# A change to a kernel

A Trainium2 kernel in raw Bass. Each change is traced through the code before it is run; then its result is given, and at the end why.

## The inputs

From the reference program:

~~~python
kernel_name = 'mk_gnn_resnorm_d1_gnn_r64_adf00f'
_drawn_inputs = setup_inputs
def setup_inputs(seed: int=0):
    np.random.seed(seed)
    _w = jnp.asarray
    def _rec_inputs():
        import jax
        import jax.numpy as jnp
        _gk = jax.random.key(seed)
        x = -0.0001006 + 1 * jax.random.normal(jax.random.fold_in(_gk, 1), (100000, 96), jnp.float32)
        src = jax.random.randint(jax.random.fold_in(_gk, 2), (50000,), 0, 100000, jnp.int32)
        dst = jnp.minimum((100000 * jax.random.uniform(jax.random.fold_in(_gk, 3), (50000,)) ** 2.0).astype(jnp.int32), 99999)
        _o = jnp.argsort(dst, stable=True)
        src = src[_o]
        dst = dst[_o]
        edge_attr_32 = 0.000196303 + 1.00016 * jax.random.normal(jax.random.fold_in(_gk, 11), (50000, 32), jnp.float32)
        return (x, src, dst, edge_attr_32)
    x, src, dst, edge_attr_32 = _rec_inputs()
    def _L0_gnn_setup():
        import jax, jax.numpy as jnp
        import numpy as np
        N, E = (50000, 12500)
        DIN = DOUT = 96
        DE = 32
        def _egnn_conv(x, src, dst, edge_attr, W_msg, W_edge, W_root, b):
            msg = x[src] @ W_msg + edge_attr @ W_edge
            agg = jax.ops.segment_max(msg, dst, num_segments=x.shape[0])
            agg = jnp.where(jnp.isneginf(agg), 0.0, agg)
            return agg + x @ W_root + b
        key = jax.random.key(seed)
        ks = jax.random.split(key, 10)
        rn = lambda k, sh, sc: jax.random.normal(k, sh, jnp.float32) * sc
        return {'X': rn(ks[0], (N, DIN), 1.0), 'edge_index': jax.random.randint(ks[1], (2, E), 0, N, jnp.int32), 'edge_attr': rn(ks[2], (E, DE), 1.0), 'W1_msg': rn(ks[3], (DIN, DOUT), DIN ** (-0.5)), 'W1_edge': rn(ks[4], (DE, DOUT), DE ** (-0.5)), 'W1_root': rn(ks[5], (DIN, DOUT), DIN ** (-0.5)), 'b1': jnp.zeros((DOUT,), jnp.float32), 'W2_msg': rn(ks[6], (DOUT, DOUT), DOUT ** (-0.5)), 'W2_edge': rn(ks[7], (DE, DOUT), DE ** (-0.5)), 'W2_root': rn(ks[8], (DOUT, DOUT), DOUT ** (-0.5)), 'b2': jnp.zeros((DOUT,), jnp.float32)}
    _L0_gnn_all = _L0_gnn_setup()
    _L0_gnn_in = {k: v for k, v in _L0_gnn_all.items() if k in ('W1_msg', 'W1_edge', 'W1_root', 'b1', 'W2_msg', 'W2_edge', 'W2_root', 'b2')}
    del _L0_gnn_all
    return {'x': x, 'src': src, 'dst': dst, 'edge_attr_32': edge_attr_32, 'L0_gnn_W1_msg': _L0_gnn_in['W1_msg'], 'L0_gnn_W1_edge': _L0_gnn_in['W1_edge'], 'L0_gnn_W1_root': _L0_gnn_in['W1_root'], 'L0_gnn_b1': _L0_gnn_in['b1'], 'L0_gnn_W2_msg': _L0_gnn_in['W2_msg'], 'L0_gnn_W2_edge': _L0_gnn_in['W2_edge'], 'L0_gnn_W2_root': _L0_gnn_in['W2_root'], 'L0_gnn_b2': _L0_gnn_in['b2']}
def setup_inputs(seed=0):
    import zlib
    import numpy as np
    out = dict(_drawn_inputs(seed))
    spreads = {'L0_gnn_b1': (0.0, 0.1), 'L0_gnn_b2': (0.0, 0.1)}
    factors = {}
    for name, (base, spread) in spreads.items():
        noise = np.random.default_rng([zlib.crc32(name.encode()), seed]).standard_normal(out[name].shape)
        drawn = base * np.exp(spread * noise) if base else spread * noise
        out[name] = jnp.asarray(drawn.astype(out[name].dtype))
    for name, factor in factors.items():
        out[name] = (out[name] * factor).astype(out[name].dtype)
    return out
~~~

## The kernel

This version passes the check below. Parts that the changes do not touch are left out, as marked.

~~~python
from contextlib import ExitStack
import concourse.bass as bass
from concourse import mybir
F32 = mybir.dt.float32
BF16 = mybir.dt.bfloat16
I32 = mybir.dt.int32
ALU = mybir.AluOpType
ACT = mybir.ActivationFunctionType
AX_X = mybir.AxisListType.X
P = 128
GROUP = 4
RI = 16
SB = P * RI
SPARE = 2 * SB
SLOPE = 0.01
EPS = 1e-5
BIG = 3.3895313892515355e38
DMA = 16
LAST = 6
META_STEPS = 21
NORM_STEPS = 3
BACK_STEP = 1
SCAN = GROUP * P
def gnn(nc, x, src, dst, edge_attr, weights, out):
    N, D = x.shape
    E, DE = edge_attr.shape
    K = D + DE
    NSB, E_LEFT = divmod(E, SB)
    NBL, N_LEFT = divmod(N, SB)
    EJ = 8
    EP, NP = E_LEFT // EJ, N_LEFT // RI
    assert K == P and EP * EJ == E_LEFT and NP * RI == N_LEFT and EP <= P and NP <= P
    assert NSB % 2 == 0 and NBL == 2 * NSB and NBL % LAST == 0
    HALF = RI // 2
    NG = RI // GROUP
    EG_LEFT = EJ // GROUP
    SB_USES = (NSB // 2 + 1, NSB // 2)
    EDGE_GROUPS = NSB * NG + EG_LEFT
    BLOCKS = NBL + 1
    MP = 125
    MC = E // MP
    assert MP * MC == E
    with ExitStack() as ctx:
        def sb(name, shape, dt):
            return ctx.enter_context(nc.sbuf_tensor(name, shape, dt))
        def psum(name, shape):
            return ctx.enter_context(nc.psum_tensor(name, shape, F32))
        def sem(name):
            return ctx.enter_context(nc.semaphore(name))
        def sems(name, n=2):
            return [sem(f"{name}{i}") for i in range(n)]
        root = [nc.dram_tensor(f"root{i}", (N + SPARE, D), F32, kind="Internal").ap() for i in range(2)]
        rows_to_dram = nc.dram_tensor("scatter_rows", (E,), I32, kind="Internal").ap()
        keep_dram = nc.dram_tensor("keep_row", (E,), BF16, kind="Internal").ap()
        needs_dram = nc.dram_tensor("needs_table", (BLOCKS, 2), I32, kind="Internal").ap()
# ... lines 56 to 64 left out
        src_now = sb("src_now", [P, 2, RI], I32)
        rows_now = sb("rows_now", [P, 2, RI], I32)
        stats = sb("stats", [P, RI, 6], F32)
        small = sb("small", [P, 2, 6, RI], F32)
        slopes = sb("slopes", [P, 1], F32)
        eps = sb("eps", [P, 1], F32)
        first = sb("first", [P, NSB + 1], I32)
        below = sb("below", [P, 2, NSB + 1], F32)
        share = sb("share", [P, 2, NSB + 1], F32)
        bound_i = sb("bound_i", [P, 1], I32)
        bound = sb("bound", [P, 1], F32)
        needs = sb("needs", [P, 2], I32)
        needs_f = sb("needs_f", [P, 2], F32)
        gathered = [shared[:, i * RI * K:(i + 1) * RI * K].rearrange("p (r k) -> p r k", k=K) for i in range(2)]
# ... lines 79 to 90 left out
        def meta(i, dt):
            a = flat[0:MP, meta_at - (i + 1) * MC:meta_at - i * MC]
            return a if dt is F32 else a.bitcast(dt)
        this_dst, next_dst, prev_dst, number = (meta(i, I32) for i in range(4))
# ... lines 95 to 105 left out
        preset, dst_in, meta_step, meta_out = sem("preset"), sem("dst_in"), sem("meta_step"), sem("meta_out")
        numbered, spare_zeroed = sem("numbered"), sem("spare_zeroed")
# ... lines 108 to 111 left out
        src_staged, rows_in, edges_turned = sems("src_staged"), sems("rows_in"), sems("edges_turned")
        attr_in, attr_placed = sem("attr_in"), sem("attr_placed")
        et_full, et_free, et_scaled = sems("et_full", NG - 1), sems("et_free"), sems("et_scaled")
        em_full, em_free = sem("em_full"), sem("em_free")
        keep_in, scan_part, scanned = sem("keep_in"), sem("scan_part"), sem("scanned")
        eb_full, eb_free = sem("eb_full"), sem("eb_free")
        pool_open = sem("pool_open")
        rows_staged = sems("rows_staged")
        staged, scattered = sems("staged"), [sems("scattered_a"), sems("scattered_b")]
        last_in, leaky_done = sems("last_in", 3), sem("leaky_done")
        y_full, y_free = sems("y_full", NG), [sems("y_free_a", NG), sems("y_free_b", NG)]
        vec_step, var_done, dev_done = sem("vec_step"), sem("var_done"), sem("dev_done")
        inverted, scaled = sem("inverted"), sem("scaled")
        out_stored = sems("out_stored")
        def blocks(a, width):
            return a[0:NBL * SB, :].rearrange("(b p r) d -> b p (r d)", p=P, r=width)
        def rows_left(a):
            return a[NBL * SB:N, :].rearrange("(p r) d -> p (r d)", r=RI)
# ... lines 130 to 138 left out
        dst_row = dst.rearrange("(a e) -> a e", a=1)
        LAYER_ROWS = ((NSB // 2 * RI + EJ) * DMA, NSB // 2 * RI * DMA)
        class Slot:
            def __init__(self, layer, it, odd):
                self.layer, self.odd, self.full = layer, odd, it is not None
                self.s = 2 * it + odd if self.full else NSB
                self.half = it if self.full else NSB // 2
                self.use = layer * SB_USES[odd] + self.half
                self.order = layer * (NSB + 1) + self.s
                self.ep, self.ej = (P, RI) if self.full else (EP, EJ)
                self.egroups = NG if self.full else EG_LEFT
                self.cols = self.ep * self.ej
                self.np = P if self.full else NP
                self.nblocks = 2 if self.full else 1
                self.ngroups = NG * self.nblocks
            def block(self, k):
                return 2 * self.s + k
            def block_use(self, k):
                return self.layer * (NSB + (1 if k == 0 else 0)) + self.s
            def ngroup_use(self, j):
                return self.layer * BLOCKS * (NG // 2) + self.block(j // NG) * (NG // 2) + (j % NG) // 2
            def root_use(self, j):
                return self.layer * BLOCKS + self.block(j // NG)
            def egroup_use(self, q):
                return self.layer * (EDGE_GROUPS // 2) + self.s * (NG // 2) + q // 2
            def egroup(self, q):
                return self.layer * EDGE_GROUPS + self.s * NG + q
            def rows(self):
                return self.layer * LAYER_ROWS[self.odd] + (self.half * RI + self.ej) * DMA
            def nodes_turned(self, j):
                if j % NG == NG - 1:
                    return block_turned[j // NG], self.block_use(j // NG) + 1
                return nt_full[j % NG], self.root_use(j) + 1
            def edges_turned(self, q):
                if q == self.egroups - 1:
                    return edges_turned[self.odd], self.use + 1
                return et_full[q], (self.order if q == 0 else self.layer * NSB + self.s) + 1
            def stages(self):
                if self.layer:
                    return SB_USES[self.odd] + (self.half + 1) * DMA
                return self.half + 1
            def scan_parts(self):
                return self.layer * (NSB * (NG - 1) + EG_LEFT - 1) + self.s * (NG - 1)
        def slots(body, eng, layer):
            for odd in range(2):
                body(Slot(layer, 0, odd))
            with eng.Fori(1, NSB // 2) as it:
                for odd in range(2):
                    body(Slot(layer, it, odd))
            body(Slot(layer, None, 0))
        def staggered(body, eng, layer):
            body(None, Slot(layer, 0, 0), None)
            body(Slot(layer, 0, 0), Slot(layer, 0, 1), None)
            body(Slot(layer, 0, 1), Slot(layer, 1, 0), Slot(layer, 0, 0))
            with eng.Fori(1, NSB // 2 - 1) as it:
                body(Slot(layer, it, 0), Slot(layer, it, 1), Slot(layer, it - 1, 1))
                body(Slot(layer, it, 1), Slot(layer, it + 1, 0), Slot(layer, it, 0))
            end = NSB // 2 - 1
            body(Slot(layer, end, 0), Slot(layer, end, 1), Slot(layer, end - 1, 1))
            body(Slot(layer, end, 1), Slot(layer, None, 0), Slot(layer, end, 0))
            body(Slot(layer, None, 0), None, Slot(layer, end, 1))
            body(None, None, Slot(layer, None, 0))
        def counts(t, n, back):
            groups = t.egroups if t else 0, n.ngroups if n else 0, back.egroups if back else 0
            return *groups, max(groups[0] + 1, groups[1] + 1, (BACK_STEP if t else 0) + groups[2])
        def stage(eng, t, copy):
            if isinstance(t.s, int) and t.s == 0:
                eng.wait_ge(block_turned[0], (t.layer + 1) * (NSB + 1))
                eng.wait_ge(block_turned[1], (t.layer + 1) * NSB)
            eng.wait_ge(eb_free, t.egroup(t.egroups))
            eng.wait_ge(scattered[t.layer][t.odd], t.half * RI * DMA)
            tiles = bass.ds(t.s * RI, t.ej)
            to, of = nodes_in[0:t.ep, t.odd, 0:t.ej * D], hold[0:t.ep, tiles, :].rearrange("p r d -> p (r d)")
            copy(to, of).then_inc(staged[t.odd], DMA if t.layer else 1)
        def root_to_sbuf(eng, t, j):
            bank, half = j % 2, (j % NG) // 2
            eng.wait_ge(no_full[bank], t.ngroup_use(j) + 1)
            if j % 2 == 0:
                eng.wait_ge(root_stored[half], DMA * t.root_use(j))
            at = slice((j % 2) * GROUP * D, (j % 2 + 1) * GROUP * D)
            to, of = root_out[0:t.np, half, at], no_ps[bank][0:t.np, 0:GROUP * D]
            return lambda copy: copy(to, of).then_inc(no_free[bank], 1)
        class Last:
            def __init__(self, it, k):
                it, k = it + k // LAST, k % LAST
                self.b = LAST * it + k
                self.use2, self.use3 = it * (LAST // 2) + k // 2, it * (LAST // 3) + k // 3
                self.k2, self.k3 = k % 2, k % 3
                self.full = not (isinstance(self.b, int) and self.b == NBL)
                self.n = P if self.full else NP
                self.there = not (isinstance(self.b, int) and self.b >= BLOCKS)
        def last_phase(eng, body):
            for k in range(LAST):
                body(0, k)
            with eng.Fori(1, NBL // LAST - 1) as it:
                for k in range(LAST):
                    body(it, k)
            for k in range(LAST + 1):
                body(NBL // LAST - 1, k)
        block = ctx.enter_context(nc.Block())
        @block.sync
        def _(sp):
            sp.dma_start(src_all[:, 0:NSB * RI].rearrange("p (s r) -> p s r", r=RI), src_full).then_inc(src_in, DMA)
            sp.wait_ge(preset, 1)
            sp.dma_start(src_all[0:EP, NSB * RI:NSB * RI + EJ], src_left).then_inc(src_in, DMA)
            for layer in range(2):
                w_msg, w_e, w_r, bias = weights[4 * layer:4 * layer + 4]
# ... lines 246 to 248 left out
                sp.dma_start(w_root[D:D + 1, layer, :], bias.rearrange("(a d) -> a d", a=1)).then_inc(weights_in, DMA)
            sp.dma_start(this_dst, dst.rearrange("(p c) -> p c", c=MC)).then_inc(dst_in, DMA)
            sp.wait_ge(preset, 3)
            last = (MP - 1) * MC
            sp.dma_start(next_dst[0:MP - 1, :], dst[1:last + 1].rearrange("(p c) -> p c", c=MC)).then_inc(dst_in, DMA)
            sp.dma_start(next_dst[MP - 1:MP, 0:MC - 1], dst_row[:, last + 1:E]).then_inc(dst_in, DMA)
            sp.dma_start(prev_dst[0:1, 1:MC], dst_row[:, 0:MC - 1]).then_inc(dst_in, DMA)
            sp.dma_start(prev_dst[1:MP, :], dst[MC - 1:E - 1].rearrange("(p c) -> p c", c=MC)).then_inc(dst_in, DMA)
            with nc.allow_non_contiguous_dma(reason="the first dst of each superblock"):
                sp.dma_start(first[0:BLOCKS, :], dst_row[:, 0:E:SB].to_broadcast([BLOCKS, NSB + 1])).then_inc(dst_in, DMA)
            sp.wait_ge(zeroed, 1)
            for layer in range(2):
                for i in range(SPARE // SB):
                    to = root[layer][N + i * SB:N + (i + 1) * SB, :].rearrange("(p r) d -> p (r d)", r=RI)
                    sp.dma_start(to, zero_rows).then_inc(spare_zeroed, DMA)
            sp.wait_ge(meta_step, META_STEPS)
            sp.dma_start(rows_to_dram.rearrange("(p c) -> p c", c=MC), target).then_inc(meta_out, DMA)
            sp.dma_start(keep_dram.rearrange("(p c) -> p c", c=MC), keep_all).then_inc(meta_out, DMA)
            sp.dma_start(needs_dram, needs[0:BLOCKS, :]).then_inc(meta_out, DMA)
            def loads(t):
                h = h_of[t.layer]
                for k in range(t.nblocks):
# ... lines 271 to 275 left out
                    if k == 0:
                        sp.wait_ge(attr_placed, t.order)
                        if t.full:
                            sp.dma_start(attr[:], attr_full[t.s]).then_inc(attr_in, DMA)
                        else:
                            sp.dma_start(attr[0:EP, 0:EJ * DE], attr_left).then_inc(attr_in, DMA)
            def load_rows(t):
                if t.layer:
                    stage(sp, t, sp.dma_start)
                sp.wait_ge(scattered[t.layer][t.odd], t.half * RI * DMA)
                if t.full:
                    sp.dma_start(rows_now[:, t.odd, :], to_full[t.s]).then_inc(rows_staged[t.odd], DMA)
                else:
                    sp.dma_start(rows_now[0:EP, t.odd, 0:EJ], to_left).then_inc(rows_staged[t.odd], DMA)
            for layer in range(2):
                slots(loads, sp, layer)
                slots(load_rows, sp, layer)
                if layer == 0:
                    for odd in range(2):
                        sp.wait_ge(scattered[0][odd], LAYER_ROWS[odd])
        @block.gpsimd
        def _(pool):
            nc.gpsimd.memset(ident[:], 0.0).then_inc(numbered, 1)
            pool.wait_ge(numbered, 1)
            nc.gpsimd.affine_select(out=ident[:], in_=ident[:], compare_op=ALU.not_equal, fill=1.0, base=0,
                                    pattern=[[-1, P]], channel_multiplier=1).then_inc(ident_done, 1)
            nc.gpsimd.iota(number, pattern=[[1, MC]], base=0, channel_multiplier=MC).then_inc(numbered, 1)
            nc.gpsimd.iota(bound_i[:], pattern=[[0, 1]], base=SB, channel_multiplier=SB).then_inc(numbered, 1)
            def gather(t):
                pool.wait_ge(src_staged[t.odd], t.layer * SB_USES[0] + t.half + 1)
                pool.wait_ge(edges_turned[t.odd], t.use)
                pool.sem_inc(pool_open, 1)
                for i in range(t.ej):
                    nc.gpsimd.indirect_dma_start(
                        out=gathered[t.odd][0:t.ep, i, 0:D], out_offset=None, in_=h_of[t.layer],
                        in_offset=bass.IndirectOffsetOnAxis(ap=src_now[0:t.ep, t.odd, i:i + 1], axis=0),
                    ).then_inc(rows_in[t.odd], DMA)
            def scatter(t):
                pool.wait_ge(staged[t.odd], t.stages())
                pool.wait_ge(rows_staged[t.odd], DMA * (t.use + 1))
                pool.sem_inc(pool_open, 1)
                for i in range(t.ej):
                    nc.gpsimd.indirect_dma_start(
                        out=root[t.layer],
                        out_offset=bass.IndirectOffsetOnAxis(ap=rows_now[0:t.ep, t.odd, i:i + 1], axis=0),
                        in_=nodes_in[0:t.ep, t.odd, i * D:(i + 1) * D], in_offset=None, compute_op=ALU.add,
                    ).then_inc(scattered[t.layer][t.odd], DMA)
            for layer in range(2):
                slots(gather, pool, layer)
                pool.wait_ge(spare_zeroed, 2 * (SPARE // SB) * DMA)
                for half in range(2):
                    pool.wait_ge(root_stored[half], (layer + 1) * BLOCKS * DMA)
                slots(scatter, pool, layer)
                for odd in range(2):
                    pool.wait_ge(scattered[layer][odd], LAYER_ROWS[odd])
        @block.tensor
        def _(pe):
            pe.wait_ge(ident_done, 1)
            pe.wait_ge(weights_in, 8 * DMA)
            pe.wait_ge(zeroed, 2)
            def turn_nodes(t, j):
                k, g, bank = j // NG, j % NG, j % 2
                if g == 0:
                    pe.wait_ge(block_in[k], DMA * (t.block_use(k) + 1))
                pe.wait_ge(nt_free[bank], t.ngroup_use(j))
                for i in range(GROUP):
                    at = (g * GROUP + i) * D
                    last = nc.tensor.transpose(nt_ps[bank][0:D, i * t.np:(i + 1) * t.np],
                                               nodes_in[0:t.np, k, at:at + D], ident[0:t.np, 0:t.np])
                last.then_inc(t.nodes_turned(j)[0], 1)
            def root_of(t, j):
                bank = j % 2
                pe.wait_ge(nt_free[bank], t.ngroup_use(j) + 1)
                pe.wait_ge(no_free[bank], t.ngroup_use(j))
                for i in range(GROUP):
                    last = nc.tensor.matmul(no_ps[bank][0:t.np, i * D:(i + 1) * D],
                                            nodes_t[0:D + 1, bank, i * t.np:(i + 1) * t.np],
                                            w_root[0:D + 1, t.layer, :], start=True, stop=True)
                last.then_inc(no_full[bank], 1)
            def turn_edges(t, q):
                bank = q % 2
                if q == 0:
                    pe.wait_ge(rows_in[t.odd], t.rows())
                    pe.wait_ge(attr_placed, t.order + 1)
                pe.wait_ge(et_free[bank], t.egroup_use(q))
                for i in range(GROUP):
                    last = nc.tensor.transpose(et_ps[bank][:, i * t.ep:(i + 1) * t.ep],
                                               gathered[t.odd][0:t.ep, q * GROUP + i, :], ident[0:t.ep, 0:t.ep])
                last.then_inc(t.edges_turned(q)[0], 1)
            def messages(t, q):
                bank = q % 2
                pe.wait_ge(et_free[bank], t.egroup_use(q) + 1)
                pe.wait_ge(em_free, t.egroup(q))
                ins = nc.tensor.matmul(em_ps[0:D, 0:GROUP * t.ep], w_edge[:, t.layer, :],
                                       edges_t[:, 0:GROUP * t.ep], start=True, stop=True)
                ins.then_inc(em_full, 1)
            def turn_back(t, q):
                pe.wait_ge(scanned, t.order + 1)
                pe.wait_ge(eb_free, t.egroup(q))
                for i in range(GROUP):
                    cols = msgs[t.odd][0:D, q * GROUP + i:t.cols:t.ej]
                    last = nc.tensor.transpose(eb_ps[0:t.ep, i * D:(i + 1) * D], cols, ident[0:D, 0:D])
                last.then_inc(eb_full, 1)
            def slot(t, n, back):
                egroups, ngroups, bgroups, steps = counts(t, n, back)
# ... lines 381 to 391 left out
                        turn_back(back, j - first_back)
            for layer in range(2):
                staggered(slot, pe, layer)
            pe.wait_ge(eb_free, 2 * EDGE_GROUPS)
            def add(it, k):
                t = Last(it, k)
                pe.wait_ge(leaky_done, t.b + 1)
                for g in range(NG):
                    pe.wait_ge(y_free[t.k2][g], t.use2)
                    cols = slice(g * GROUP * D, (g + 1) * GROUP * D)
                    y = y_ps[t.k2][g][0:t.n, 0:GROUP * D]
                    nc.tensor.matmul(y, ident[0:t.n, 0:t.n], last_x[t.k3][0:t.n, cols], start=True, stop=False)
                    nc.tensor.matmul(y, ident[0:t.n, 0:t.n], last_root[t.k3][0:t.n, cols], start=False,
                                     stop=True).then_inc(y_full[g], 1)
            last_phase(pe, add)
        @block.scalar
        def _(act):
            act.wait_ge(meta_out, 3 * DMA)
            def read_nodes(t, j):
                bank = j % 2
                act.wait_ge(*t.nodes_turned(j))
                act.wait_ge(no_full[bank], t.ngroup_use(j))
                cols = slice(0, GROUP * t.np)
                nc.scalar.activation(nodes_t[0:D, bank, cols], nt_ps[bank][0:D, cols], ACT.Copy,
                                     scale=SLOPE if t.layer else 1.0,
                                     ).then_inc((nt_scaled if t.layer else nt_free)[bank], 1)
            def read_edges(t, q):
                bank = q % 2
                act.wait_ge(*t.edges_turned(q))
                act.wait_ge(em_full, t.egroup(q))
                cols = slice(0, GROUP * t.ep)
                nc.scalar.activation(edges_t[:, cols], et_ps[bank][:, cols], ACT.Copy,
                                     scale=slopes[:, 0:1] if t.layer else 1.0,
                                     ).then_inc((et_scaled if t.layer else et_free)[bank], 1)
            def read_messages(t, q):
                act.wait_ge(em_full, t.egroup(q) + 1)
                if q == 0:
                    act.wait_ge(scanned, t.order)
                    view = keep_full[t.s] if t.full else keep_left
                    act.dma_start(keep[0:D, 0:t.cols], view.to_broadcast([D, t.cols])).then_inc(keep_in, DMA)
                to = msgs[t.odd][0:D, 0:t.cols].rearrange("d (p r) -> d p r", r=t.ej)[:, :, q * GROUP:(q + 1) * GROUP]
                nc.scalar.activation(to, em_ps[0:D, 0:GROUP * t.ep].rearrange("d (i p) -> d p i", i=GROUP),
                                     ACT.Copy).then_inc(em_free, 1)
            def read_root(t, j):
                root_to_sbuf(act, t, j)(nc.scalar.copy)
            def store_root(t, j):
                half = (j % NG) // 2
                act.wait_ge(no_free[0], t.ngroup_use(j - 1) + 1)
                act.wait_ge(no_free[1], t.ngroup_use(j) + 1)
                view = root[t.layer]
                at = slice(half * HALF * D, (half + 1) * HALF * D)
                if t.full:
                    to = blocks(view, RI)[t.block(j // NG)][:, at]
                else:
                    to = rows_left(view)[:, at]
                act.dma_start(to, root_out[0:t.np, half, :]).then_inc(root_stored[half], DMA)
            def slot(t, n, back):
                egroups, ngroups, bgroups, steps = counts(t, n, back)
# ... lines 450 to 460 left out
                            store_root(n, j - 2)
                    if t and j == 1:
                        store_root(t, t.ngroups - 1)
            for layer in range(2):
                staggered(slot, act, layer)
                if layer == 0:
                    slots(lambda t: stage(act, t, nc.scalar.copy), act, layer)
            act.wait_ge(eb_full, 2 * EDGE_GROUPS)
            def load(t, before=None):
                need = [act.value_load(needs_dram[bass.ds(t.b, 1), odd:odd + 1], min_val=1, max_val=LAYER_ROWS[odd])
                        for odd in range(2)]
                if before:
                    act.wait_ge(y_full[NG - 1], before.b + 1)
                for odd in range(2):
                    act.wait_ge(scattered[1][odd], need[odd])
                x_at = blocks(x, RI)[t.b] if t.full else rows_left(x)
                root_at = blocks(root[1], RI)[t.b] if t.full else rows_left(root[1])
                act.dma_start(last_root[t.k3][0:t.n, :], root_at).then_inc(last_in[t.k3], DMA)
                act.dma_start(last_x[t.k3][0:t.n, :], x_at).then_inc(last_in[t.k3], DMA)
            def deviation(t):
                act.wait_ge(var_done, t.b + 1)
                nc.scalar.activation(small[0:t.n, t.k2, 3, :], small[0:t.n, t.k2, 2, :], ACT.Sqrt,
                                     bias=eps[0:t.n, 0:1]).then_inc(dev_done, 1)
            def normalise(t, g):
                for i in range(GROUP):
                    r = g * GROUP + i
                    last = nc.scalar.activation(
                        last_out[t.k2][0:t.n, r * D:(r + 1) * D], y_ps[t.k2][g][0:t.n, i * D:(i + 1) * D],
                        ACT.Identity, bias=small[0:t.n, t.k2, 5, r:r + 1], scale=small[0:t.n, t.k2, 4, r:r + 1])
                last.then_inc(y_free[t.k2][g], 1)
            def finish(it, k):
                t, following, ahead = Last(it, k), Last(it, k + 1), Last(it, k + 4)
                act.wait_ge(scaled, t.b + 1)
                act.wait_ge(out_stored[t.k2], DMA * t.use2)
                for g in range(NG):
                    if g == NG - 1 and following.there:
                        deviation(following)
                    normalise(t, g)
                    if g == 0 and ahead.there:
                        load(ahead, following)
                act.wait_ge(y_free[t.k2][NG - 1], t.use2 + 1)
                out_at = blocks(out, RI)[t.b] if t.full else rows_left(out)
                act.dma_start(out_at, last_out[t.k2][0:t.n, :]).then_inc(out_stored[t.k2], DMA)
            for k in range(3):
                load(Last(0, k))
# ... lines 506 to 508 left out
            for k2 in range(2):
                act.wait_ge(out_stored[k2], DMA * ((BLOCKS + 1 - k2) // 2))
        @block.vector
        def _(dve):
# ... lines 513 to 519 left out
            nc.vector.memset(slopes[D:K, :], 1.0)
            nc.vector.memset(msgs[1][0:D, SB - 1:SB], -BIG).then_inc(zeroed, 1)
            def stage_src(s, odd, before):
                dve.wait_ge(rows_in[odd], before)
                nc.vector.tensor_copy(src_now[:, odd, :], src_all[:, bass.ds(s * RI, RI)]).then_inc(src_staged[odd], 1)
            def link(ins):
                link.n += 1
                ins.then_inc(meta_step, 1)
                dve.wait_ge(meta_step, link.n)
            link.n = 0
            def metadata():
                dve.wait_ge(dst_in, 6 * DMA)
                dve.wait_ge(numbered, 3)
                link(nc.vector.tensor_tensor(same_next, this_dst, next_dst, ALU.is_equal))
                link(nc.vector.tensor_scalar(number, number, SPARE - 1, None, ALU.bitwise_and))
                link(nc.vector.tensor_scalar(spare, number, float(N), None, ALU.add))
                link(nc.vector.tensor_tensor(step, spare, this_dst, ALU.subtract))
                link(nc.vector.tensor_tensor(step, step, same_next, ALU.mult))
                link(nc.vector.tensor_tensor(target, step, this_dst, ALU.add))
                link(nc.vector.tensor_tensor(same_prev, this_dst, prev_dst, ALU.is_equal))
                link(nc.vector.tensor_scalar(same_prev, same_prev, -0.5, 2.0, ALU.add, ALU.mult))
                link(nc.vector.tensor_scalar(keep_all, same_prev, BIG, None, ALU.mult))
                link(nc.vector.tensor_copy(bound[:], bound_i[:]))
                link(nc.vector.memset(share[:], 0.0))
                link(nc.vector.memset(share[:, 0, 0:NSB:2], float(RI * DMA)))
                link(nc.vector.memset(share[:, 1, 1:NSB:2], float(RI * DMA)))
                link(nc.vector.memset(share[:, 0, NSB:NSB + 1], float(EJ * DMA)))
                for odd in range(2):
                    link(nc.vector.tensor_scalar(below[0:BLOCKS, odd, :], first[0:BLOCKS, :], bound[0:BLOCKS, 0:1],
                                                 None, ALU.is_lt))
                    link(nc.vector.tensor_tensor(below[0:BLOCKS, odd, :], below[0:BLOCKS, odd, :],
                                                 share[0:BLOCKS, odd, :], ALU.mult))
                    link(nc.vector.tensor_reduce(needs_f[0:BLOCKS, odd:odd + 1], below[0:BLOCKS, odd, :], AX_X, ALU.add))
                link(nc.vector.tensor_scalar(needs[0:BLOCKS, :], needs_f[0:BLOCKS, :], 1.0, None, ALU.max))
                assert link.n == META_STEPS
            def place_attr(t):
                dve.wait_ge(attr_in, DMA * (t.order + 1))
                dve.wait_ge(edges_turned[t.odd], t.use)
                nc.vector.tensor_copy(gathered[t.odd][0:t.ep, 0:t.ej, D:K],
                                      attr[0:t.ep, 0:t.ej * DE].rearrange("p (r k) -> p r k", k=DE),
                                      ).then_inc(attr_placed, 1)
            def leaky_nodes(t, j):
                bank, cols = j % 2, slice(0, GROUP * t.np)
                dve.wait_ge(nt_scaled[bank], t.ngroup_use(j) - BLOCKS * (NG // 2) + 1)
                nc.vector.tensor_tensor(nodes_t[0:D, bank, cols], nt_ps[bank][0:D, cols], nodes_t[0:D, bank, cols],
                                        ALU.max).then_inc(nt_free[bank], 1)
            def leaky_edges(t, q):
                bank, cols = q % 2, slice(0, GROUP * t.ep)
                dve.wait_ge(et_scaled[bank], t.egroup_use(q) - EDGE_GROUPS // 2 + 1)
                nc.vector.tensor_tensor(edges_t[:, cols], et_ps[bank][:, cols], edges_t[:, cols],
                                        ALU.max).then_inc(et_free[bank], 1)
            def read_root(t, j):
                root_to_sbuf(dve, t, j)(nc.vector.tensor_copy)
# ... lines 573 to 585 left out
            def read_back(t, q):
                dve.wait_ge(eb_full, t.egroup(q) + 1)
                if t.full:
                    to = hold[:, bass.ds(t.s * RI + q * GROUP, GROUP), :]
                else:
                    to = hold[0:EP, NSB * RI + q * GROUP:NSB * RI + (q + 1) * GROUP, :]
                nc.vector.tensor_copy(to, eb_ps[0:t.ep, 0:GROUP * D].rearrange("p (r d) -> p r d", d=D)).then_inc(eb_free, 1)
            def slot(t, n, back):
# ... lines 594 to 598 left out
                for j in range(max(steps, egroups + 1 + scans)):
# ... lines 600 to 612 left out
                    if 0 <= j - egroups - 1 < scans:
                        scan(t, j - egroups - 1)
            dve.wait_ge(src_in, 2 * DMA)
            for layer in range(2):
                if layer == 0:
                    stage_src(0, 0, 0)
                    stage_src(1, 1, 0)
                    metadata()
                    dve.wait_ge(meta_out, 3 * DMA)
                    dve.wait_ge(spare_zeroed, 2 * (SPARE // SB) * DMA)
                else:
                    stage_src(0, 0, LAYER_ROWS[0])
                    stage_src(1, 1, LAYER_ROWS[1])
                staggered(slot, dve, layer)
            def leaky(t):
                dve.wait_ge(last_in[t.k3], 2 * DMA * (t.use3 + 1))
                r = last_root[t.k3][0:t.n, :]
                nc.vector.scalar_tensor_tensor(r, r, SLOPE, r, ALU.mult, ALU.max).then_inc(leaky_done, 1)
            def moments(it, k):
                t, ahead = Last(it, k), Last(it, k + 2)
                mean, diff, var, dev, inv, shift = (small[0:t.n, t.k2, i, :] for i in range(6))
                def step_done(ins, i):
                    ins.then_inc(vec_step, 1)
                    dve.wait_ge(vec_step, t.b * NORM_STEPS + i + 1)
                for g in range(NG):
                    dve.wait_ge(y_full[g], t.b + 1)
                    for i in range(GROUP):
                        last = nc.vector.bn_stats(stats[0:t.n, g * GROUP + i, :],
                                                  y_ps[t.k2][g][0:t.n, i * D:(i + 1) * D])
                step_done(last, 0)
                even, odd = stats[0:t.n, :, 1], stats[0:t.n, :, 4]
                if not (isinstance(t.b, int) and t.b < 2):
                    dve.wait_ge(y_free[t.k2][NG - 1], t.use2)
                nc.vector.tensor_tensor(diff, even, odd, ALU.subtract)
                nc.vector.tensor_tensor(mean, even, odd, ALU.add)
                step_done(nc.vector.tensor_tensor(var, stats[0:t.n, :, 2], stats[0:t.n, :, 5], ALU.add), 1)
                step_done(nc.vector.scalar_tensor_tensor(diff, diff, 0.25, diff, ALU.mult, ALU.mult), 2)
                nc.vector.scalar_tensor_tensor(var, var, 1.0 / D, diff, ALU.mult, ALU.add).then_inc(var_done, 1)
                if ahead.there:
                    leaky(ahead)
                dve.wait_ge(dev_done, t.b + 1)
                nc.vector.reciprocal(inv, dev).then_inc(inverted, 1)
                dve.wait_ge(inverted, t.b + 1)
                nc.vector.scalar_tensor_tensor(shift, mean, -0.5, inv, ALU.mult, ALU.mult).then_inc(scaled, 1)
            dve.wait_ge(eb_free, 2 * EDGE_GROUPS)
            leaky(Last(0, 0))
            leaky(Last(0, 1))
            last_phase(dve, moments)
_WEIGHTS = [f"L0_gnn_{w}" for w in ("W1_msg", "W1_edge", "W1_root", "b1", "W2_msg", "W2_edge", "W2_root", "b2")]
_INS = ["x", "src", "dst", "edge_attr_32"] + _WEIGHTS
def kernel(**inputs):
# ... lines 664 to 669 left out
    for name in _INS:
        a = _np.ascontiguousarray(inputs[name])
        arrays[f"in_{name}_dram"] = a
        args.append(nc.dram_tensor(f"in_{name}_dram", a.shape, _mybir.dt.from_np(a.dtype), kind="ExternalInput").ap())
    shape = inputs["x"].shape
    out = nc.dram_tensor("out_0_dram", tuple(shape), _mybir.dt.float32, kind="ExternalOutput").ap()
# ... lines 676 to 679 left out
~~~

## The check

Each version is built for the chip and then run in the instruction-level simulator with its race detector on. The run must end, and the outputs must be finite and agree with the reference within bounds. A version can fail by a data race, a semaphore race, a deadlock, NaN or inf, wrong values, a read of memory that it has not written, or a refusal by the build. The simulator fills memory that was never written with NaN and refuses most reads of bytes that still belong to an earlier tile. The race detector takes semaphore waits and drains, with what follows from them, as order. Queue order serves between TensorE's matmuls and transposes, except in the row-tile case below; on another engine it does not order a compute instruction's write after an earlier compute instruction's read, whatever the distance. It also counts as data races, when nothing orders them, two engines on one PSUM bank and 32-partition quadrant, reads included; two matmuls from different row tiles of one tiling mode into one bank and quadrant; and two Pool instructions in which different Q7 cores both read or both write the same 16 partitions, the cores being counted from each operand's start partition. A wait on an engine's compute instruction covers its earlier compute instructions. Most reads of SBUF or PSUM bytes last written under another tensor's name are refused, padding included.

## Change 1, to the kernel above

~~~diff
--- before.py
+++ after.py
@@ -17,7 +17,7 @@
 BIG = 3.3895313892515355e38
 DMA = 16
 LAST = 6
-META_STEPS = 21
+META_STEPS = 22
 NORM_STEPS = 3
 BACK_STEP = 1
 SCAN = GROUP * P
@@ -68,8 +68,8 @@
         small = sb("small", [P, 2, 6, RI], F32)
         slopes = sb("slopes", [P, 1], F32)
         eps = sb("eps", [P, 1], F32)
-        first = sb("first", [P, NSB + 1], I32)
-        below = sb("below", [P, 2, NSB + 1], F32)
+        ends = sb("ends", [P, NSB + 1], I32)
+        reach = sb("reach", [P, 2, NSB + 1], F32)
         share = sb("share", [P, 2, NSB + 1], F32)
         bound_i = sb("bound_i", [P, 1], I32)
         bound = sb("bound", [P, 1], F32)
@@ -173,10 +173,6 @@
                 if q == self.egroups - 1:
                     return edges_turned[self.odd], self.use + 1
                 return et_full[q], (self.order if q == 0 else self.layer * NSB + self.s) + 1
-            def stages(self):
-                if self.layer:
-                    return SB_USES[self.odd] + (self.half + 1) * DMA
-                return self.half + 1
             def scan_parts(self):
                 return self.layer * (NSB * (NG - 1) + EG_LEFT - 1) + self.s * (NG - 1)
         def slots(body, eng, layer):
@@ -186,6 +182,27 @@
                 for odd in range(2):
                     body(Slot(layer, it, odd))
             body(Slot(layer, None, 0))
+        class Turn:
+            def __init__(self, layer, it, odd):
+                self.layer, self.half, self.odd = layer, it, odd
+                number = 2 * it + odd
+                self.first = isinstance(number, int) and number == 0
+                self.full = not (isinstance(number, int) and number == (0 if layer else NSB))
+                self.s = NSB - number if layer else number
+                self.use = layer * SB_USES[odd] + it
+                self.ep, self.ej = (P, RI) if self.full else (EP, EJ)
+                self.before = 0 if isinstance(it, int) and it == 0 else it * RI * DMA
+                if layer and not odd and not self.first:
+                    self.before = self.before - (RI - EJ) * DMA
+                self.held = EDGE_GROUPS * (layer + 1) if layer or not self.full else (self.s + 1) * NG
+                self.staged = SB_USES[odd] + (it + 1) * DMA if layer else it + 1
+        def turns(body, eng, layer):
+            for odd in range(2):
+                body(Turn(layer, 0, odd))
+            with eng.Fori(1, NSB // 2) as it:
+                for odd in range(2):
+                    body(Turn(layer, it, odd))
+            body(Turn(layer, NSB // 2, 0))
         def staggered(body, eng, layer):
             body(None, Slot(layer, 0, 0), None)
             body(Slot(layer, 0, 0), Slot(layer, 0, 1), None)
@@ -202,11 +219,11 @@
             groups = t.egroups if t else 0, n.ngroups if n else 0, back.egroups if back else 0
             return *groups, max(groups[0] + 1, groups[1] + 1, (BACK_STEP if t else 0) + groups[2])
         def stage(eng, t, copy):
-            if isinstance(t.s, int) and t.s == 0:
+            if t.first:
                 eng.wait_ge(block_turned[0], (t.layer + 1) * (NSB + 1))
                 eng.wait_ge(block_turned[1], (t.layer + 1) * NSB)
-            eng.wait_ge(eb_free, t.egroup(t.egroups))
-            eng.wait_ge(scattered[t.layer][t.odd], t.half * RI * DMA)
+            eng.wait_ge(eb_free, t.held)
+            eng.wait_ge(scattered[t.layer][t.odd], t.before)
             tiles = bass.ds(t.s * RI, t.ej)
             to, of = nodes_in[0:t.ep, t.odd, 0:t.ej * D], hold[0:t.ep, tiles, :].rearrange("p r d -> p (r d)")
             copy(to, of).then_inc(staged[t.odd], DMA if t.layer else 1)
@@ -221,12 +238,13 @@
         class Last:
             def __init__(self, it, k):
                 it, k = it + k // LAST, k % LAST
-                self.b = LAST * it + k
+                self.c = LAST * it + k
+                self.b = NBL - self.c
                 self.use2, self.use3 = it * (LAST // 2) + k // 2, it * (LAST // 3) + k // 3
                 self.k2, self.k3 = k % 2, k % 3
-                self.full = not (isinstance(self.b, int) and self.b == NBL)
+                self.full = not (isinstance(self.c, int) and self.c == 0)
                 self.n = P if self.full else NP
-                self.there = not (isinstance(self.b, int) and self.b >= BLOCKS)
+                self.there = not (isinstance(self.c, int) and self.c >= BLOCKS)
         def last_phase(eng, body):
             for k in range(LAST):
                 body(0, k)
@@ -254,8 +272,9 @@
             sp.dma_start(next_dst[MP - 1:MP, 0:MC - 1], dst_row[:, last + 1:E]).then_inc(dst_in, DMA)
             sp.dma_start(prev_dst[0:1, 1:MC], dst_row[:, 0:MC - 1]).then_inc(dst_in, DMA)
             sp.dma_start(prev_dst[1:MP, :], dst[MC - 1:E - 1].rearrange("(p c) -> p c", c=MC)).then_inc(dst_in, DMA)
-            with nc.allow_non_contiguous_dma(reason="the first dst of each superblock"):
-                sp.dma_start(first[0:BLOCKS, :], dst_row[:, 0:E:SB].to_broadcast([BLOCKS, NSB + 1])).then_inc(dst_in, DMA)
+            with nc.allow_non_contiguous_dma(reason="the last dst of each superblock"):
+                sp.dma_start(ends[0:BLOCKS, 0:NSB],
+                             dst_row[:, SB - 1:E:SB].to_broadcast([BLOCKS, NSB])).then_inc(dst_in, DMA)
             sp.wait_ge(zeroed, 1)
             for layer in range(2):
                 for i in range(SPARE // SB):
@@ -282,14 +301,14 @@
             def load_rows(t):
                 if t.layer:
                     stage(sp, t, sp.dma_start)
-                sp.wait_ge(scattered[t.layer][t.odd], t.half * RI * DMA)
+                sp.wait_ge(scattered[t.layer][t.odd], t.before)
                 if t.full:
                     sp.dma_start(rows_now[:, t.odd, :], to_full[t.s]).then_inc(rows_staged[t.odd], DMA)
                 else:
                     sp.dma_start(rows_now[0:EP, t.odd, 0:EJ], to_left).then_inc(rows_staged[t.odd], DMA)
             for layer in range(2):
                 slots(loads, sp, layer)
-                slots(load_rows, sp, layer)
+                turns(load_rows, sp, layer)
                 if layer == 0:
                     for odd in range(2):
                         sp.wait_ge(scattered[0][odd], LAYER_ROWS[odd])
@@ -300,7 +319,7 @@
             nc.gpsimd.affine_select(out=ident[:], in_=ident[:], compare_op=ALU.not_equal, fill=1.0, base=0,
                                     pattern=[[-1, P]], channel_multiplier=1).then_inc(ident_done, 1)
             nc.gpsimd.iota(number, pattern=[[1, MC]], base=0, channel_multiplier=MC).then_inc(numbered, 1)
-            nc.gpsimd.iota(bound_i[:], pattern=[[0, 1]], base=SB, channel_multiplier=SB).then_inc(numbered, 1)
+            nc.gpsimd.iota(bound_i[:], pattern=[[0, 1]], base=NBL * SB, channel_multiplier=-SB).then_inc(numbered, 1)
             def gather(t):
                 pool.wait_ge(src_staged[t.odd], t.layer * SB_USES[0] + t.half + 1)
                 pool.wait_ge(edges_turned[t.odd], t.use)
@@ -311,7 +330,7 @@
                         in_offset=bass.IndirectOffsetOnAxis(ap=src_now[0:t.ep, t.odd, i:i + 1], axis=0),
                     ).then_inc(rows_in[t.odd], DMA)
             def scatter(t):
-                pool.wait_ge(staged[t.odd], t.stages())
+                pool.wait_ge(staged[t.odd], t.staged)
                 pool.wait_ge(rows_staged[t.odd], DMA * (t.use + 1))
                 pool.sem_inc(pool_open, 1)
                 for i in range(t.ej):
@@ -325,7 +344,7 @@
                 pool.wait_ge(spare_zeroed, 2 * (SPARE // SB) * DMA)
                 for half in range(2):
                     pool.wait_ge(root_stored[half], (layer + 1) * BLOCKS * DMA)
-                slots(scatter, pool, layer)
+                turns(scatter, pool, layer)
                 for odd in range(2):
                     pool.wait_ge(scattered[layer][odd], LAYER_ROWS[odd])
         @block.tensor
@@ -395,7 +414,7 @@
             pe.wait_ge(eb_free, 2 * EDGE_GROUPS)
             def add(it, k):
                 t = Last(it, k)
-                pe.wait_ge(leaky_done, t.b + 1)
+                pe.wait_ge(leaky_done, t.c + 1)
                 for g in range(NG):
                     pe.wait_ge(y_free[t.k2][g], t.use2)
                     cols = slice(g * GROUP * D, (g + 1) * GROUP * D)
@@ -464,13 +483,13 @@
             for layer in range(2):
                 staggered(slot, act, layer)
                 if layer == 0:
-                    slots(lambda t: stage(act, t, nc.scalar.copy), act, layer)
+                    turns(lambda t: stage(act, t, nc.scalar.copy), act, layer)
             act.wait_ge(eb_full, 2 * EDGE_GROUPS)
             def load(t, before=None):
-                need = [act.value_load(needs_dram[bass.ds(t.b, 1), odd:odd + 1], min_val=1, max_val=LAYER_ROWS[odd])
+                need = [act.value_load(needs_dram[bass.ds(t.c, 1), odd:odd + 1], min_val=1, max_val=LAYER_ROWS[odd])
                         for odd in range(2)]
                 if before:
-                    act.wait_ge(y_full[NG - 1], before.b + 1)
+                    act.wait_ge(y_full[NG - 1], before.c + 1)
                 for odd in range(2):
                     act.wait_ge(scattered[1][odd], need[odd])
                 x_at = blocks(x, RI)[t.b] if t.full else rows_left(x)
@@ -478,7 +497,7 @@
                 act.dma_start(last_root[t.k3][0:t.n, :], root_at).then_inc(last_in[t.k3], DMA)
                 act.dma_start(last_x[t.k3][0:t.n, :], x_at).then_inc(last_in[t.k3], DMA)
             def deviation(t):
-                act.wait_ge(var_done, t.b + 1)
+                act.wait_ge(var_done, t.c + 1)
                 nc.scalar.activation(small[0:t.n, t.k2, 3, :], small[0:t.n, t.k2, 2, :], ACT.Sqrt,
                                      bias=eps[0:t.n, 0:1]).then_inc(dev_done, 1)
             def normalise(t, g):
@@ -490,7 +509,7 @@
                 last.then_inc(y_free[t.k2][g], 1)
             def finish(it, k):
                 t, following, ahead = Last(it, k), Last(it, k + 1), Last(it, k + 4)
-                act.wait_ge(scaled, t.b + 1)
+                act.wait_ge(scaled, t.c + 1)
                 act.wait_ge(out_stored[t.k2], DMA * t.use2)
                 for g in range(NG):
                     if g == NG - 1 and following.there:
@@ -539,17 +558,18 @@
                 link(nc.vector.tensor_tensor(same_prev, this_dst, prev_dst, ALU.is_equal))
                 link(nc.vector.tensor_scalar(same_prev, same_prev, -0.5, 2.0, ALU.add, ALU.mult))
                 link(nc.vector.tensor_scalar(keep_all, same_prev, BIG, None, ALU.mult))
+                link(nc.vector.memset(ends[:, NSB:], N))
                 link(nc.vector.tensor_copy(bound[:], bound_i[:]))
                 link(nc.vector.memset(share[:], 0.0))
                 link(nc.vector.memset(share[:, 0, 0:NSB:2], float(RI * DMA)))
                 link(nc.vector.memset(share[:, 1, 1:NSB:2], float(RI * DMA)))
                 link(nc.vector.memset(share[:, 0, NSB:NSB + 1], float(EJ * DMA)))
                 for odd in range(2):
-                    link(nc.vector.tensor_scalar(below[0:BLOCKS, odd, :], first[0:BLOCKS, :], bound[0:BLOCKS, 0:1],
-                                                 None, ALU.is_lt))
-                    link(nc.vector.tensor_tensor(below[0:BLOCKS, odd, :], below[0:BLOCKS, odd, :],
+                    link(nc.vector.tensor_scalar(reach[0:BLOCKS, odd, :], ends[0:BLOCKS, :], bound[0:BLOCKS, 0:1],
+                                                 None, ALU.is_ge))
+                    link(nc.vector.tensor_tensor(reach[0:BLOCKS, odd, :], reach[0:BLOCKS, odd, :],
                                                  share[0:BLOCKS, odd, :], ALU.mult))
-                    link(nc.vector.tensor_reduce(needs_f[0:BLOCKS, odd:odd + 1], below[0:BLOCKS, odd, :], AX_X, ALU.add))
+                    link(nc.vector.tensor_reduce(needs_f[0:BLOCKS, odd:odd + 1], reach[0:BLOCKS, odd, :], AX_X, ALU.add))
                 link(nc.vector.tensor_scalar(needs[0:BLOCKS, :], needs_f[0:BLOCKS, :], 1.0, None, ALU.max))
                 assert link.n == META_STEPS
             def place_attr(t):
@@ -633,15 +653,15 @@
                 mean, diff, var, dev, inv, shift = (small[0:t.n, t.k2, i, :] for i in range(6))
                 def step_done(ins, i):
                     ins.then_inc(vec_step, 1)
-                    dve.wait_ge(vec_step, t.b * NORM_STEPS + i + 1)
+                    dve.wait_ge(vec_step, t.c * NORM_STEPS + i + 1)
                 for g in range(NG):
-                    dve.wait_ge(y_full[g], t.b + 1)
+                    dve.wait_ge(y_full[g], t.c + 1)
                     for i in range(GROUP):
                         last = nc.vector.bn_stats(stats[0:t.n, g * GROUP + i, :],
                                                   y_ps[t.k2][g][0:t.n, i * D:(i + 1) * D])
                 step_done(last, 0)
                 even, odd = stats[0:t.n, :, 1], stats[0:t.n, :, 4]
-                if not (isinstance(t.b, int) and t.b < 2):
+                if not (isinstance(t.c, int) and t.c < 2):
                     dve.wait_ge(y_free[t.k2][NG - 1], t.use2)
                 nc.vector.tensor_tensor(diff, even, odd, ALU.subtract)
                 nc.vector.tensor_tensor(mean, even, odd, ALU.add)
@@ -650,9 +670,9 @@
                 nc.vector.scalar_tensor_tensor(var, var, 1.0 / D, diff, ALU.mult, ALU.add).then_inc(var_done, 1)
                 if ahead.there:
                     leaky(ahead)
-                dve.wait_ge(dev_done, t.b + 1)
+                dve.wait_ge(dev_done, t.c + 1)
                 nc.vector.reciprocal(inv, dev).then_inc(inverted, 1)
-                dve.wait_ge(inverted, t.b + 1)
+                dve.wait_ge(inverted, t.c + 1)
                 nc.vector.scalar_tensor_tensor(shift, mean, -0.5, inv, ALU.mult, ALU.mult).then_inc(scaled, 1)
             dve.wait_ge(eb_free, 2 * EDGE_GROUPS)
             leaky(Last(0, 0))
~~~

### Trace

1. The hunks, in order.
- `META_STEPS` 21 to 22: SP's wait on `meta_step`.
- `first`, `below` renamed `ends`, `reach`, same shapes [128, 25] and [128, 2, 25].
- `Slot.stages` removed.
- `Turn`, `turns` added: layer 1 runs superblocks from NSB down to 0; `before`, `held`, `staged`.
- `stage`: waits on `block_turned`, `eb_free`, `scattered` come from `Turn`.
- `Last`: counter `c`, block `b = NBL - c`, partial block first.
- The DMA into `ends[0:BLOCKS, 0:NSB]` takes the last dst of each superblock; `dst_in`.
- `load_rows` uses `t.before` and `turns`.
- `bound_i` iota: base `NBL * SB`, multiplier `-SB`.
- `scatter` uses `t.staged` and `turns`.
- `add`, `load`, `deviation`, `finish`, `moments`: semaphore counts and the `needs_dram` row move from `b` to `c`.
- `metadata`: new memset of `ends[:, NSB:]`, `is_ge` for `is_lt`; `share` unchanged.

2. Numbers. SB = 2048. E = 50000 gives NSB = 24, E_LEFT = 848, EP = 106. N = 100000 gives NBL = 48, N_LEFT = 1696, NP = 106, BLOCKS = 49. SB_USES = (13, 12). EDGE_GROUPS = 98. LAYER_ROWS = (200 × 16, 192 × 16) = (3200, 3072).

3. Links: 9 up to `keep_all`, the new memset, the `bound` copy, 4 on `share`, 6 in the loop, 1 for `needs`: 22, equal to `META_STEPS`. `dst_in` still gets six DMAs, 96 in all.

4. Is `ends` written before it is read? `dst_row[:, SB - 1:E:SB]` takes 2047, 4095, ..., 49151; the next, 51199, exceeds E, so 24 elements fill columns 0 to 23 on partitions 0 to 48. Column 24 gets N from the memset on VectorE, an int32 SBUF write on bytes apart from the DMA's. `dve.wait_ge(dst_in, 6 * DMA)` precedes it and `link` waits for it before the `is_ge` read. Its neighbours are linked too. `reach` is first written by `is_ge`. `bound` for row c is 98304 − 2048c, reaching 0 at c = 48, exact in fp32, behind `numbered >= 3`.

5. Layer 0 in `Turn`. s = number; partial at number 24 with it = 12. `before` = 256·it, `staged` = it + 1, `held` = 4(s + 1), or 98 for the partial one, which equals the old `egroup(egroups)` = 96 + 2. `use` matches `Slot.use`. Nothing moves in layer 0.

6. Layer 1 in `Turn`. Number 0: s = 24, slot 0, 8 DMAs, `scattered[1][0]` reaches 128. Number 1: s = 23, slot 1. Number 2 (it = 1): `before` = 256 − 128 = 128, all of turn 0. Middle, it = 6, odd 0: 1536 − 128 = 1408 = 128 + 5 × 256. Last, it = 12, s = 0, full: 3072 − 128 = 2944, ending at 3200. Slot 1 ends at 3072. NSB is even, so s and number share parity. `held` = 196 is the total of `eb_free`, so all of `hold` is back before staging. `staged` = 13 + 16(it + 1) follows the 13 layer-0 increments. `self.before` puts the scatter of turn it − 1 ahead of the refill of `nodes_in` and `rows_now`.

7. What does `needs` now hold? Row c sums `share` over superblocks whose last dst is at least 98304 − 2048c. dst is sorted, so these form a suffix in s, which is a prefix of the new order, and the partial one (share 128, slot 0) is always in it. Slot 0 gives 128 + 256m; slot 1 gives 256m, raised to 1 by `ALU.max` when m = 0.

8. Row 0. dst[49151] sits at quantile 0.98304, so about 100000 × 0.9664 ≈ 96640, below 98304 by far more than the sampling spread (about 115). Row 0 is (128, 1). Row 1, bound 96256: 96640 passes, giving (128, 256). Row 48: (3200, 3072). All lie inside `min_val=1, max_val=LAYER_ROWS[odd]`. The old table never clamped: `first[0]` and `first[1]` ≈ 168 are both under 2048, so row 0 was at least 256 on each side. The value 1 is new.

9. Suspicion A: can `act.wait_ge(scattered[1][1], 1)` at c = 0 be met by different increments? Turn 1 issues 16 indirect DMAs, each `.then_inc(scattered[t.layer][t.odd], DMA)`, with no wait between them. The Trainium skill, "DMA: Bandwidth & Descriptors", states that on the GpSimd path each of the 16 engines posts its own +1, that only the full count means the data landed, and that DMAs in flight on one semaphore can fill each other's count. The value 1 is therefore reachable by any engine of any of 16 DMAs. No printed line closes this. The data side is harmless, since s = 23 writes no row at or above 98304 other than spare rows from N on.

10. Suspicion B: is the wait on slot 0 a settled point? At c = 0 ScalarE waits for 128. Pool issues turn 2 after `staged[0] >= 45`, which SP raises after its own wait on `scattered[1][0] >= 128`. Turn 2's increments thus follow all of turn 0's, and 128 means turn 0 complete. The same chain holds for 128 + 256m and for 256m on slot 1. This closes.

11. Suspicion C: does a read of `root[1]` meet a scatter still in flight? A superblock left out of row c has last dst below the start of block b, so its real rows lie below the block; its other rows go to N + (number & 4095), outside `rows_left`, which ends at N. `out=root[t.layer]` names the whole tensor, and the Trainium skill does not say how such a destination is tracked; by addresses the bytes are disjoint. `root_stored` precedes every scatter through Pool's wait, and row c always waits for turn 0.

12. The partial block first. c = 0 uses 106 partitions of `last_root[0]`, `last_x[0]`, `y_ps[0]`, `small[:, 0]`, `stats`, `last_out[0]`. The next users, c = 1 for `stats`, c = 2 and c = 3 for the rest, write all 128 partitions before reading. Matmuls restart with `start=True`. `last_phase` runs c = 0 to 5, 6 to 41, 42 to 48; the loop never holds c = 0, and `there` ends at c = 49. Counts by `c` take the values that `b` took. No new wait cycle appears: `held` = 196 depends on no staging or scatter of layer 1.

13. Left out: parts of `kernel`, `loads`, `scan`, `slot`, and lines 506 to 508 of the ScalarE block; the verdict does not rest on them.

14. Weighing. Counts, initialisation and values close in steps 3 to 7 and 10 to 12. The one open point is step 9: the first load of the last phase waits for 1 on a semaphore that 16 unordered DMAs raise, a value the passing version never reached with these inputs. It occurs on every schedule and comes before any read of `root[1]`. The whole-tensor destination of step 11 ranks below it. The forecast is a semaphore race on `scattered_b1`; a pass needs the check to accept a partial count.

Verdict before the run: it fails with a semaphore race (chance of passing: 36 in 100).

### Result

The version failed with a semaphore race.

~~~text
SemaphoreRace: Activation (I-5027) waits for semaphore $157 scattered_b1 >= 1, which can be met by Pool (I-1113) (incremented it to 16) and also by Pool (I-1149) (incremented it to 208): on hardware the wait may pass after either.
~~~

## Trying a fix

Step 9 found it: row 0 of `needs` is (128, 1), and Activation's wait for `scattered_b1` >= 1 is met at 16 (I-1113) or 208 (I-1149), both inside turn 1's sixteen increments. Counting superblock 23 in every row makes the least value 256, turn 1's full count.

~~~diff
--- before.py
+++ after.py
@@ -559,5 +559,5 @@
                 link(nc.vector.tensor_scalar(same_prev, same_prev, -0.5, 2.0, ALU.add, ALU.mult))
                 link(nc.vector.tensor_scalar(keep_all, same_prev, BIG, None, ALU.mult))
-                link(nc.vector.memset(ends[:, NSB:], N))
+                link(nc.vector.memset(ends[:, NSB - 1:], N))
                 link(nc.vector.tensor_copy(bound[:], bound_i[:]))
                 link(nc.vector.memset(share[:], 0.0))
~~~

Column 23 of `ends` now passes every bound, so row 0 becomes (128, 256) and no clamp to 1 acts. Turn 3 raises `scattered_b1` only after SP has waited for 256, so 256 is settled; a common clamp of 256 would have broken slot 0 at 128. The memset follows the DMA through `dst_in`, and the link count stays 22. The remaining risk is a race on `root[1]` that this message hid. Chance of passing: 85 in 100.

The patched version passed the check.

The run confirms that a whole-turn threshold of 256 on `scattered_b1` passes and shows no second fault; the patched version was not run on a chip. The patch cures the fault for the check by real added order: the first loads give up starting before turn 1 lands. The `ALU.max` clamp stays, now idle; its instruction is still needed, because it also writes `needs_f` into the int32 `needs`.

## Why change 1 failed

By the message's rule, a wait that several unordered increments of one batch can meet is a race, even where the data are safe. Before the change the same clamp to 1 was idle, because every entry was at least a whole turn. The chip would likely come to no harm: odd superblocks scatter only below row 98304 or into spare rows from N, outside the block read.

On a chip. Only the checker objects to this; by the code and the pages no harm to the result on a chip follows (not run).

The trace in hindsight. Step 9 decided it, on the value 1 worked out in step 8; the slot totals 3200 and 3072 and the 22 links recount. One slip bears on nothing decided: step 6 gives `staged` as 13 + 16(it + 1), which holds for slot 0 alone; by `SB_USES` = (13, 12), slot 1 counts from 12. Step 8 rests on an estimate of the drawn dst, which the message's ">= 1" confirms. The result settles step 14's doubt: the check refuses a partial count. Step 11's whole-tensor destination `out=root[t.layer]` stays in the patched version, where loads of `root[1]` can still start before the last scatter turns, and the check does not object. Nothing decided rested on the left-out lines of step 13.

To carry over. When a change reorders the DMAs behind a table of semaphore thresholds computed from data, work out the smallest entry for the first consumer, and check that no entry, whether it comes from the sums or from a clamp such as max with 1, falls inside a batch of unordered DMAs on that semaphore.
